# A change to a kernel

A Trainium2 kernel in raw Bass. Each change is traced through the code before it is run; then its result is given, and at the end why.

## The inputs

From the reference program:

~~~python
kernel_name = 'mk_seq_postln_d1_jaxref_r4_1a34f2'
~~~

The reference program's inputs, by name, type and shape:

~~~text
L0_attn_x: float32 [4, 1024, 256]
L0_attn_Wq: float32 [256, 256]
L0_attn_Wk: float32 [256, 256]
L0_attn_Wv: float32 [256, 256]
L0_attn_Wo: float32 [256, 256]
L0_ffn_ln_w: float32 [256]
L0_ffn_ln_b: float32 [256]
L0_ffn_router_w: float32 [256, 8]
L0_ffn_gate_w: float32 [8, 256, 512]
L0_ffn_up_w: float32 [8, 256, 512]
L0_ffn_down_w: float32 [8, 512, 256]
L0_ffn_sh_gate: float32 [256, 512]
L0_ffn_sh_up: float32 [256, 512]
L0_ffn_sh_down: float32 [512, 256]
~~~

## The kernel

This version passes the check below. Parts that the changes do not touch are left out, as marked.

~~~python
from contextlib import ExitStack
import itertools
import concourse.bass as bass
from concourse import mybir
import numpy as np
F32 = mybir.dt.float32
BF16 = mybir.dt.bfloat16
I32 = mybir.dt.int32
ALU = mybir.AluOpType
ACT = mybir.ActivationFunctionType
X = mybir.AxisListType.X
P = 128
BATCH, SEQ, D = 4, 1024, 256
# ... lines 14 to 16 left out
DC = D // P
BLOCK = 512
BT = BLOCK // P
# ... lines 20 to 34 left out
EXPERTS = 8
# ... lines 36 to 48 left out
    def sb(self, name, shape, dtype=F32):
        return self.ctx.enter_context(self.nc.sbuf_tensor(name, shape, dtype))
# ... lines 51 to 105 left out
    last, previous = {}, {}
    for user in users:
        previous[user] = last.get(bank[user])
        last[bank[user]] = user
# ... lines 110 to 257 left out
def project(nc, io, keep, scratch):
# ... lines 259 to 267 left out
    with ExitStack() as ctx:
        b = Bufs(nc, ctx)
        w_qk = b.sb("w_qk", [P, 2, DC, D])
        w_v = b.sb("w_v", [P, DC, D])
        tables = b.sb("tables", [P, 2, 4, BLOCK])
        x_t = b.sb("x_t", [P, BLOCKS, DC, BLOCK])
# ... lines 274 to 290 left out
        x_cols = io["x_cols"].rearrange("(c p) t -> p c t", p=P)
        block = ctx.enter_context(nc.Block())
        @block.sync
        def _(sp):
# ... lines 295 to 305 left out
            sp.dma_start(w_qk[:, 0], io["Wq"].rearrange("(c p) o -> p c o", p=P)).then_inc(wq_in, 16)
            sp.dma_start(tables[:, 0], io["tables"][:, 0]).then_inc(tables_in[0], 16)
            sp.dma_start(w_v[:], io["Wv"].rearrange("(c p) o -> p c o", p=P)).then_inc(wv_in, 16)
            sp.dma_start(w_qk[:, 1], io["Wk"].rearrange("(c p) o -> p c o", p=P)).then_inc(wk_in, 16)
            load_x(1)
            sp.dma_start(tables[:, 1], io["tables"][:, 1]).then_inc(tables_in[1], 16)
            sp.dma_start(keep["wo_t"][:], io["Wo"].rearrange("(c p) o -> p c o", p=P)).then_inc(wo_in, 16)
# ... lines 313 to 326 left out
        def _(pe):
            def pair(k):
                i, which = k // 2, k % 2
                wait(pe, qk_read, k - 1)
                for e in range(2):
                    for c in range(DC):
                        last = nc.tensor.matmul(qk_ps[:, k % 2, e], w_qk[:, which, c, e * P:(e + 1) * P],
                                                x_t[:, i, c], start=(c == 0), stop=(c == DC - 1))
                last.then_inc(qk_done, 1)
            def values(k):
                i, half = k // 2, k % 2
                wait(pe, v_kept, k - 1)
                for t in range(2):
                    for c in range(DC):
                        at = (2 * half + t) * P
                        last = nc.tensor.matmul(v_ps[:, k % 2, t], x_t[:, i, c, at:at + P], w_v[:, c],
                                                start=(c == 0), stop=(c == DC - 1))
# ... lines 344 to 380 left out
                i, half = k // 2, k % 2
                batch, odd = i // 2, i % 2
                act.wait_ge(v_done, k + 1)
                dst = v_all[:, batch * GROUPS:(batch + 1) * GROUPS, odd * BT + 2 * half:odd * BT + 2 * half + 2]
                nc.scalar.copy(dst.rearrange("p g t e -> p t g e"),
                               v_ps[:, k % 2].rearrange("p t (g e) -> p t g e", g=GROUPS)).then_inc(v_kept, 1)
            for k in range(PAIRS):
                high(k)
                late = k == PAIRS - 1
                for n in values_after[k][:2] if late else values_after[k]:
                    keep_v(n)
                mid(k)
            for n in values_after[PAIRS - 1][2:]:
                keep_v(n)
            m.negate(act, first)
        @block.vector
        def _(dve):
            def turn(k):
                i, which = k // 2, k % 2
                dve.wait_ge(qk_done, k + 1)
                wide = [P, 2, BLOCK]
                cos = tables[:, i % 2, 2 * which].unsqueeze(1).to_broadcast(wide)
                sin = tables[:, i % 2, 2 * which + 1].unsqueeze(1).to_broadcast(wide)
                nc.vector.tensor_tensor(cosed[:, k % 2], qk_ps[:, k % 2], cos, ALU.mult)
                wait(dve, rot_ready, k)
                nc.vector.tensor_tensor(sined_ps[:], qk_ps[:, k % 2], sin, ALU.mult).then_inc(qk_read, 1)
            def add(k):
                dve.wait_ge(qk_read, k + 1)
                wait(dve, rest_ready, k - 1)
                wait(dve, high_ready, k - 1)
                nc.vector.tensor_tensor(rot[:, k % 2, 0], cosed[:, k % 2, 0], sined_ps[:, 1], ALU.subtract)
                nc.vector.tensor_tensor(rot[:, k % 2, 1], cosed[:, k % 2, 1], sined_ps[:, 0],
                                        ALU.add).then_inc(rot_ready, 1)
            for k in range(PAIRS):
                if k == 0:
                    dve.wait_ge(tables_in[0], 16)
                if k == 2:
                    dve.wait_ge(tables_in[1], 16)
                turn(k)
                add(k)
            dve.wait_ge(m.wide_made, 1)
            m.reduce(dve, first, range(m.PIECES))
            m.combine(dve, first)
            m.reduce(dve, second, range(m.EARLY))
        @block.gpsimd
        def _(pool):
            nc.gpsimd.memset(keep["ident"][:], 0.0).then_inc(ident_half, 1)
            pool.wait_ge(ident_half, 1)
            nc.gpsimd.affine_select(out=keep["ident"][:], in_=keep["ident"][:], compare_op=ALU.not_equal, fill=1.0,
                                    base=0, pattern=[[-1, P]], channel_multiplier=1).then_inc(ident_made, 1)
            pool.wait_ge(ident_made, 1)
            m.make_masks(pool)
            def subtract_high(k):
                pool.wait_ge(high_ready, k + 1)
                wait(pool, low_ready, k - 1)
                nc.gpsimd.tensor_tensor(rest[:, k % 2], rot[:, k % 2], parts[:, k % RING, 0],
                                        ALU.subtract).then_inc(rest_ready, 1)
            def subtract_mid(k):
                pool.wait_ge(mid_ready, k + 1)
                nc.gpsimd.tensor_tensor(parts[:, k % RING, 2], rest[:, k % 2], parts[:, k % RING, 1],
                                        ALU.subtract).then_inc(low_ready, 1)
            pool.wait_ge(m.k_ones, 1)
            for k in range(PAIRS):
                subtract_high(k)
                if k:
                    subtract_mid(k - 1)
            subtract_mid(PAIRS - 1)
            pool.wait_ge(low_ready, PAIRS)
            m.split_neg(pool, first)
def rope_tables():
    dim = np.arange(0, DK, 2, dtype=np.float32)
    inv_freq = (np.float32(1.0) / np.power(np.float32(THETA), dim / np.float32(DK))).astype(np.float32)
    angle = np.arange(SEQ, dtype=np.float32)[None, :] * inv_freq[:, None]
    pair = np.arange(P) // GROUP % (DK // 2)
    cos, sin = np.cos(angle)[pair], np.sin(angle)[pair]
    scale = np.float32(DK ** -0.5)
    both = np.stack([cos * scale, sin * scale, cos, sin], axis=1).astype(np.float32)
    return np.ascontiguousarray(both.reshape(P, 4, 2, BLOCK).transpose(0, 2, 1, 3))
def rope_order():
    return [(g * GROUP + h) * DK + 2 * j + e
# ... lines 461 to 475 stand in the diff
        self.heads = b.sb("heads_in", [P, 2, BT, GROUPS, GD])
        self.heads_t = b.sb("heads_t", [P, DC, BLOCK])
        self.x1 = b.sb("x1", [P, 2, BT, D])
        self.xf = b.sb("xf", [P, BT, D])
        self.xf_t = b.sb("xf_t", [P, 2, DC, BLOCK])
        self.row = b.sb("row", [P, 2, BT, RECORD])
        self.stats = b.sb("stats", [P, BT, 6])
        self.moments = b.sb("moments", [P, BT, 2])
        self.var_eps = b.sb("var_eps", [P, BT])
        self.rstd = b.sb("rstd", [P, BT])
        self.minus_half = b.sb("minus_half", [P, BT])
        self.top = b.sb("top", [P, BT])
        self.score = b.sb("score", [P, 2, BT])
        self.is_top = b.sb("is_top", [P, BT, EXPERTS])
        self.candidate = b.sb("candidate", [P, BT, EXPERTS])
        self.number = b.sb("number", [P, BT, EXPERTS])
        self.number_i = b.sb("number_i", [P, BT, EXPERTS], I32)
        self.first = b.sb("first", [P, BT])
        self.chosen = b.sb("chosen", [P, BT, EXPERTS])
        self.chosen_bf = b.sb("chosen_bf", [P, BT + 1, EXPERTS], BF16)
        self.rank = b.sb("rank", [P, BT, EXPERTS])
        self.place = b.sb("place", [P, BT])
        self.place_i = b.sb("place_i", [P, 2, BT], I32)
        self.rank_now = b.sb("rank_now", [P, BT])
        self.counts = b.sb("counts", [P, EXPERTS])
        self.before = b.sb("before", [P, P], BF16)
        self.ones = b.sb("ones", [P, P], BF16)
        self.token_i = b.sb("token_i", [P, BT], I32)
        self.token = b.sb("token", [P, 2, BT])
        self.tail_row = b.sb("tail_row", [P, RECORD])
        self.tail_token_i = b.sb("tail_token_i", [P, 1], I32)
        self.lane_i = b.sb("lane_i", [P, EXPERTS], I32)
        self.slot_i = b.sb("slot_i", [P, SLOTS], I32)
        self.ones_e = b.sb("ones_e", [P, EXPERTS])
        self.ffn_in, self.small_in = b.sem("ffn_in"), b.sem("small_in")
        self.res_in = [b.sem("res_in0"), b.sem("res_in1")]
        self.heads_in = [b.sem("heads_in0"), b.sem("heads_in1")]
        self.const_step, self.vec_const = b.sem("const_step"), b.sem("vec_const")
        self.heads_turned, self.heads_t_kept = b.sem("heads_turned"), b.sem("heads_t_kept")
        self.wo_done, self.x1_made, self.xf_made = b.sem("wo_done"), b.sem("x1_made"), b.sem("xf_made")
        self.xf_turned, self.xf_t_kept = b.sem("xf_turned"), b.sem("xf_t_kept")
        self.routed, self.chosen_made, self.ranked, self.placed = (
            b.sem("routed"), b.sem("chosen_made"), b.sem("ranked"), b.sem("placed"))
        self.moments_made, self.rstd_made = b.sem("moments_made"), b.sem("rstd_made")
        self.pool_step = b.sem("pool_step")
        self.top_made, self.tanh_made, self.score_made, self.row_made, self.token_made = (
            b.sem("top_made"), b.sem("tanh_made"), b.sem("score_made"), b.sem("row_made"), b.sem("token_made"))
        self.rows_scattered = [b.sem("rows_scattered0"), b.sem("rows_scattered1")]
        self.sums_scattered = [b.sem("sums_scattered0"), b.sem("sums_scattered1")]
        self.front_step, self.up_done, self.added = b.sem("front_step"), b.sem("up_done"), b.sem("added")
        self.dve_stood, self.pool_stood = b.sem("dve_stood"), b.sem("pool_stood")
        self.front_ps = self.route_ps = None
    def load(self, sp, i, batch, odd):
        wait(sp, self.xf_made, i - 1)
        wait(sp, self.heads_turned, i - 1)
        sp.dma_start(self.res[:, odd], self.x_blocks[i]).then_inc(self.res_in[odd], 16)
        for g in range(GROUPS):
            sp.dma_start(self.heads[:, odd, :, g], self.scratch["heads"][batch * GROUPS + g, odd].rearrange(
                "p (t e) -> p t e", t=BT)).then_inc(self.heads_in[odd], 16)
    def turn_heads(self, pe, i, batch, odd):
        nc = self.nc
        pe.wait_ge(self.heads_in[odd], 16 * GROUPS * (batch + 1))
        wait(pe, self.xf_t_kept, i)
        for c in range(DC):
            for t in range(BT):
                last = nc.tensor.transpose(
                    self.front_ps[:, c, t * P:(t + 1) * P],
                    self.heads[:, odd, t, 2 * c:2 * c + 2].rearrange("p g e -> p (g e)"), self.ident[:])
        last.then_inc(self.heads_turned, 1)
    def times_wo(self, pe, i, batch, odd, tiles=range(BT)):
        nc = self.nc
        pe.wait_ge(self.heads_t_kept, i + 1)
        for t in tiles:
            for c in range(DC):
                last = nc.tensor.matmul(self.front_ps[:, t // 2, t % 2 * D:(t % 2 + 1) * D],
                                        self.heads_t[:, c, t * P:(t + 1) * P], self.wo_t[:, c],
                                        start=(c == 0), stop=(c == DC - 1))
        if t == BT - 1:
            last.then_inc(self.wo_done, 1)
    def turn_xf(self, pe, i, batch, odd):
        nc = self.nc
        pe.wait_ge(self.xf_made, i + 1)
        for c in range(DC):
            for t in range(BT):
                last = nc.tensor.transpose(self.front_ps[:, c, t * P:(t + 1) * P],
                                           self.xf[:, t, c * P:(c + 1) * P], self.ident[:])
        last.then_inc(self.xf_turned, 1)
    def route(self, pe, i, batch, odd):
# ... lines 564 to 573 stand in the diff
        nc = self.nc
        pe.wait_ge(self.chosen_made, i + 1)
        out = self.route_ps[:, self.RANKS:self.RANKS + (BT + 1) * EXPERTS].rearrange("p (t e) -> p t e", e=EXPERTS)
        nc.tensor.matmul(out, self.before[:], self.chosen_bf[:], start=True, stop=False)
        for t in range(BT):
            last = nc.tensor.matmul(out[:, t + 1:], self.ones[:], self.chosen_bf[:, t].unsqueeze(1).to_broadcast(
                [P, BT - t, EXPERTS]), start=False, stop=(t == BT - 1))
        last.then_inc(self.ranked, 1)
    def keep_heads(self, act, copy, i, batch, odd):
        act.wait_ge(self.heads_turned, i + 1)
        wait(act, self.wo_done, i)
        copy(self.heads_t[:], self.front_ps[:]).then_inc(self.heads_t_kept, 1)
    def keep_xf(self, act, copy, i, batch, odd):
        act.wait_ge(self.xf_turned, i + 1)
        wait(act, self.up_done, BT * (i - 1))
        copy(self.xf_t[:, odd], self.front_ps[:]).then_inc(self.xf_t_kept, 1)
    def make_tanh(self, act, i, batch, odd):
        nc = self.nc
        act.wait_ge(self.top_made, i + 1)
        nc.scalar.activation(self.score[:, 0], self.top[:], ACT.Tanh, scale=0.5).then_inc(self.tanh_made, 1)
    def scale_rows(self, act, i, batch, odd):
        nc = self.nc
        act.wait_ge(self.score_made, i + 1)
        wait(act, self.rows_scattered[odd], 16 * BT * batch)
        for t in range(BT):
            last = nc.scalar.activation(self.row[:, odd, t, :D], self.xf[:, t], ACT.Copy, scale=self.score[:, 1, t:t + 1])
        last.then_inc(self.row_made, 1)
    def link(self, dve, i, instruction):
        self.n += 1
        instruction.then_inc(self.front_step, 1)
        dve.wait_ge(self.front_step, self.VEC_STEPS * i + self.n)
    def take_moments(self, dve, i, source):
        nc = self.nc
        for t in range(BT):
            last = nc.vector.bn_stats(self.stats[:, t], source[:, t])
        self.link(dve, i, last)
        stand(dve, self.dve_stood)
        for t in range(BT):
            last = nc.vector.bn_aggr(self.moments[:, t], self.stats[:, t])
        last.then_inc(self.moments_made, 1)
    def add_heads(self, dve, i, batch, odd):
        nc = self.nc
        self.n = 0
        dve.wait_ge(self.wo_done, i + 1)
        dve.wait_ge(self.res_in[odd], 16 * (batch + 1))
        self.link(dve, i, nc.vector.tensor_tensor(
            self.res[:, odd].rearrange("p t d -> p (t d)"), self.front_ps[:].rearrange("p c n -> p (c n)"),
            self.res[:, odd].rearrange("p t d -> p (t d)"), ALU.add))
        wait(dve, self.rstd_made, 2 * i)
        self.take_moments(dve, i, self.res[:, odd])
    def norm_first(self, dve, i, batch, odd):
        nc = self.nc
        dve.wait_ge(self.rstd_made, 2 * i + 1)
        wait(dve, self.added, BT * (i - 1))
        for t in range(BT):
            last = nc.vector.tensor_scalar(self.x1[:, odd, t], self.res[:, odd, t], self.moments[:, t, 0:1],
                                           self.rstd[:, t:t + 1], ALU.subtract, ALU.mult)
        self.link(dve, i, last)
        self.take_moments(dve, i, self.x1[:, odd])
    def scale_second(self, dve, i, batch, odd):
        nc = self.nc
        dve.wait_ge(self.rstd_made, 2 * i + 2)
        wait(dve, self.row_made, i)
        for t in range(BT):
            last = nc.vector.scalar_tensor_tensor(self.xf[:, t], self.x1[:, odd, t], self.moments[:, t, 0:1], self.ln_w[:],
                                                  ALU.subtract, ALU.mult)
        self.link(dve, i, last)
    def shift_second(self, dve, i, batch, odd):
        nc = self.nc
        for t in range(BT):
            last = nc.vector.scalar_tensor_tensor(self.xf[:, t], self.xf[:, t], self.rstd[:, t:t + 1], self.ln_b[:],
                                                  ALU.mult, ALU.add)
        last.then_inc(self.xf_made, 1)
    def choose(self, dve, i, batch, odd):
# ... lines 648 to 654 stand in the diff
        self.link(dve, i, nc.vector.tensor_tensor(self.is_top[:], logits, self.top[:].unsqueeze(2).to_broadcast(wide), ALU.is_ge))
        self.link(dve, i, nc.vector.scalar_tensor_tensor(self.candidate[:], self.is_top[:], -float(EXPERTS), self.number[:],
                                               ALU.mult, ALU.add))
        self.link(dve, i, nc.vector.tensor_reduce(self.first[:], self.candidate[:], X, ALU.min))
        self.link(dve, i, nc.vector.tensor_scalar(self.first[:], self.first[:], float(EXPERTS), None, ALU.add))
        self.link(dve, i, nc.vector.tensor_tensor(self.chosen[:], self.number[:], self.first[:].unsqueeze(2).to_broadcast(wide),
                                        ALU.is_equal))
        wait(dve, self.ranked, i)
        nc.vector.tensor_copy(self.chosen_bf[:, :BT], self.chosen[:]).then_inc(self.chosen_made, 1)
        wait(dve, self.rows_scattered[odd], 16 * BT * batch)
        nc.vector.tensor_copy(self.row[:, odd, :, D], self.token[:, odd]).then_inc(self.token_made, 1)
    def make_score(self, dve, i, batch, odd):
        nc = self.nc
        dve.wait_ge(self.tanh_made, i + 1)
        wait(dve, self.row_made, i)
        nc.vector.tensor_scalar(self.score[:, 1], self.score[:, 0], 0.5, 0.5, ALU.mult, ALU.add).then_inc(self.score_made, 1)
    def find_place(self, dve, i, batch, odd):
        nc = self.nc
        dve.wait_ge(self.ranked, i + 1)
        wide = [P, BT, EXPERTS]
        ranks = self.route_ps[:, self.RANKS:self.RANKS + (BT + 1) * EXPERTS].rearrange("p (t e) -> p t e", e=EXPERTS)
        self.link(dve, i, nc.vector.tensor_tensor(self.rank[:], ranks[:, :BT],
                                        self.counts[:].unsqueeze(1).to_broadcast(wide), ALU.add))
        self.link(dve, i, nc.vector.tensor_tensor(self.counts[:], self.counts[:], ranks[:, BT], ALU.add))
        self.link(dve, i, nc.vector.tensor_tensor(self.rank[:], self.rank[:], self.chosen[:], ALU.mult))
        self.link(dve, i, nc.vector.tensor_reduce(self.rank_now[:], self.rank[:], X, ALU.add))
        self.link(dve, i, nc.vector.scalar_tensor_tensor(self.place[:], self.first[:], float(REGION), self.rank_now[:],
                                               ALU.mult, ALU.add))
        wait(dve, self.rows_scattered[odd], 16 * BT * batch)
        wait(dve, self.sums_scattered[odd], 16 * BT * batch)
        nc.vector.tensor_copy(self.place_i[:, odd], self.place[:]).then_inc(self.placed, 1)
        dve.wait_ge(self.token_made, i + 1)
        self.link(dve, i, nc.vector.tensor_scalar(self.token[:, odd], self.token[:, odd], float(2 * BLOCK), None, ALU.add))
        while self.n < self.VEC_STEPS:
            self.link(dve, i, nc.vector.tensor_copy(self.place[:, :1], self.place[:, 1:2]))
    def make_rstd(self, pool, i, which):
        nc = self.nc
        k = 2 * i + which
        pool.wait_ge(self.moments_made, k + 1)
        stand(pool, self.pool_stood)
        nc.gpsimd.tensor_scalar(self.var_eps[:], self.moments[:, :, 1], EPS, None, ALU.add).then_inc(self.pool_step, 1)
        pool.wait_ge(self.pool_step, k + 1)
        nc.gpsimd.tensor_tensor(self.rstd[:], self.var_eps[:], self.minus_half[:], ALU.pow).then_inc(self.rstd_made, 1)
    def make_consts(self, pool):
        nc = self.nc
        nc.gpsimd.memset(self.minus_half[:], -0.5).then_inc(self.const_step, 1)
        nc.gpsimd.memset(self.ones[:], 1.0).then_inc(self.const_step, 1)
        nc.gpsimd.memset(self.before[:], 1.0).then_inc(self.const_step, 1)
        nc.gpsimd.iota(self.number_i[:], pattern=[[0, BT], [1, EXPERTS]], base=0,
                       channel_multiplier=0).then_inc(self.const_step, 1)
        nc.gpsimd.iota(self.token_i[:], pattern=[[P, BT]], base=0, channel_multiplier=1).then_inc(self.const_step, 1)
        nc.gpsimd.iota(self.tail_token_i[:], pattern=[[0, 1]], base=TOKENS, channel_multiplier=1).then_inc(self.const_step, 1)
        nc.gpsimd.iota(self.lane_i[:], pattern=[[REGION, EXPERTS]], base=0, channel_multiplier=1).then_inc(self.const_step, 1)
        nc.gpsimd.iota(self.slot_i[:], pattern=[[1, SLOTS]], base=0, channel_multiplier=0).then_inc(self.const_step, 1)
# ... lines 709 to 715 stand in the diff
                                pattern=[[1, P]], channel_multiplier=-1).then_inc(self.const_step, 1)
        pool.wait_ge(self.const_step, self.CONSTS)
    def start_vector(self, dve):
        nc = self.nc
        nc.vector.memset(self.counts[:], 0.0).then_inc(self.vec_const, 1)
        nc.vector.memset(self.chosen_bf[:], 0.0).then_inc(self.vec_const, 1)
        dve.wait_ge(self.vec_const, 2)
        dve.wait_ge(self.const_step, self.CONSTS)
        dve.wait_ge(self.small_in, 16 * 3)
        for odd in range(2):
            nc.vector.tensor_scalar(self.token[:, odd], self.token_i[:], float(odd * BLOCK), None,
                                    ALU.add).then_inc(self.vec_const, 1)
# ... lines 728 to 734 stand in the diff
        sp.dma_start(self.sh_up[:], io["sh_up"].rearrange("(c p) n -> p c n", p=P)).then_inc(self.ffn_in, 16)
def attend(nc, io, keep, scratch):
    ident, v_all, m, f = keep["ident"], keep["v_all"], keep["maxima"], keep["front"]
    OPEN = {"turn_heads": (UNITS - 2, 8), "times_wo": (UNITS - 2, 9), "norm": (UNITS - 1, 0), "scale": (UNITS - 1, 3),
            "turn_xf": (UNITS - 1, 7), "route": (UNITS - 1, 9)}
    RING = Unit.RING
    steps, places = m.steps, m.places
    STEPS = len(steps)
    DIAGONAL = [s for s, (c, mt, _) in enumerate(steps) if mt >= BT * c]
    k_stack, q_stack, normed = m.k_stack, m.q_stack, m.normed
    with ExitStack() as ctx:
        b = Bufs(nc, ctx)
        probs = b.sb("probs", [P, RING, GROUP, BLOCK])
        v_ones = b.sb("v_ones", [P, RING, SEQ_TILES, GROUP, 2 * DK])
        out_t = b.sb("out_t", [P, 2, BLOCK])
        recip = b.sb("recip", [P, 2, BT, GROUP])
        heads_out = b.sb("heads_out", [P, 2, BT, GROUP, DK])
        scores_ps = b.ps("scores_ps", [P, 2, 2, BLOCK])
        out_ps = b.ps("out_ps", [P, BLOCK])
        v_filled, v_grouped = b.sem("v_filled"), b.sem("v_grouped")
        scores_done, exp_done, masked = b.sem("scores_done"), b.sem("exp_done"), b.sem("masked")
        pv_done, out_copied = b.sem("pv_done"), b.sem("out_copied")
        out_turned, recip_done = b.sem("out_turned"), b.sem("recip_done")
        heads_stored = [b.sem("heads_stored0"), b.sem("heads_stored1")]
        pool_stood = m.pool_stood
        f.front_ps, f.route_ps = m.max_ps[:, :DC], m.max_ps[:, 0]
        block = ctx.enter_context(nc.Block())
        @block.sync
        def _(sp):
            def load(u):
                if not u.exists():
                    return
                wait(sp, scores_done, 2 * STEPS * (u.i - 2))
                m.load(sp, u, range(m.STACK_DMAS))
            def store_heads(u, c):
                if isinstance(u.i, int) and u.i < 0:
                    return
                sp.wait_ge(normed, 2 * u.i + c + 1)
                sp.dma_start(scratch["heads"][u.i, c],
                             heads_out[:, c].rearrange("p t h d -> p (t h d)")).then_inc(heads_stored[c], 16)
            def step(u):
                load(u.ahead(2))
                store_heads(u.ahead(-1), 1)
                store_heads(u, 0)
                m.send_neg(sp, u.ahead(1))
                if u.i == GROUPS + 2:
                    for c in range(2):
                        sp.wait_ge(heads_stored[c], 16 * GROUPS)
                    f.load_shared(sp)
                    f.load(sp, 0, 0, 0)
                    f.load(sp, 1, 0, 1)
            each_unit(step)
            store_heads(Unit.number(UNITS - 1), 1)
            for c in range(2):
                sp.wait_ge(heads_stored[c], 16 * UNITS)
        @block.tensor
        def _(pe):
            def score(u, s, pair):
                c, mt, n0 = steps[s]
                if s == 0 and pair == 0:
                    pe.wait_ge(m.neg_loaded, 16 * PARTS * (u.i + 1))
                wait(pe, exp_done, 2 * (STEPS * u.i + s) + pair - 1)
                for k in range(2):
                    h = 2 * pair + k
                    last = nc.tensor.matmul(scores_ps[:, pair, k, n0:],
                                            k_stack[:ROWS_MAX, u.slot, h, mt * P:(mt + 1) * P],
                                            q_stack[:ROWS_MAX, u.slot, h, c * BLOCK + n0:(c + 1) * BLOCK],
                                            start=True, stop=True)
                last.then_inc(scores_done, 1)
            def times_v(u, s):
                if isinstance(u.i, int) and u.i < 0:
                    return
                c, mt, n0 = steps[s]
                if s == 0:
                    pe.wait_ge(v_grouped, u.i + 1)
                if mt == 0:
                    wait(pe, out_copied, 2 * u.i + c)
                if s in DIAGONAL:
                    pe.wait_ge(masked, len(DIAGONAL) * u.i + DIAGONAL.index(s) + 1)
                else:
# ... lines 815 to 971 left out
def feed(nc, io, keep, scratch, out):
# ... lines 973 to 975 left out
    sh_gate, sh_up, x1, xf_t, place_i = f.sh_gate, f.sh_up, f.x1, f.xf_t, f.place_i
# ... lines 977 to 983 left out
    with ExitStack() as ctx:
# ... lines 985 to 1011 left out
        front_ps = b.ps("front_ps", [P, DC, BLOCK])
# ... lines 1013 to 1029 left out
        f.front_ps, f.route_ps = front_ps, hidden_ps
        block = ctx.enter_context(nc.Block())
        gate_copied, up_copied, act_stood = b.sem("gate_copied"), b.sem("up_copied"), b.sem("act_stood")
        gate_now = f.heads[:].rearrange("p o t g e -> p o (t g e)").rearrange("p o (c n) -> p o c n", c=DC)
        up_now = f.res[:].rearrange("p o t d -> p o (t d)").rearrange("p o (c n) -> p o c n", c=DC)
# ... lines 1035 to 1040 left out
        def _(sp):
            sp.dma_start(sh_down[:], io["sh_down"].rearrange("(c p) n -> p c n", p=P)).then_inc(down_in, 16)
# ... lines 1043 to 1080 left out
        def _(pe):
            def gate(i, n, odd):
                pe.wait_ge(xf_t_kept, i + 1)
                wait(pe, silu_made, IC * i + n - 1)
                for c in range(DC):
                    last = nc.tensor.matmul(gate_ps[:, n % 2], sh_gate[:, c, n * P:(n + 1) * P], xf_t[:, odd, c],
                                            start=(c == 0), stop=(c == DC - 1))
                last.then_inc(gate_done, 1)
            def up(i, n, odd):
                wait(pe, hidden_made, IC * i + n - 1)
                for c in range(DC):
                    last = nc.tensor.matmul(up_ps[:, n % 2], sh_up[:, c, n * P:(n + 1) * P], xf_t[:, odd, c],
                                            start=(c == 0), stop=(c == DC - 1))
# ... lines 1094 to 1108 left out
            def turn_rows(j):
# ... lines 1110 to 1116 left out
                for c in range(DC):
# ... lines 1118 to 1120 left out
            def expert_gate(j):
# ... lines 1122 to 1126 left out
                for n in range(IC):
                    for c in range(DC):
                        last = nc.tensor.matmul(gate_ps[:, j % 2, n * P:(n + 1) * P],
                                                gate_now[:, j % 2, c, n * P:(n + 1) * P],
                                                rows_t[:, j % 2, c * P:(c + 1) * P],
                                                start=(c == 0), stop=(c == DC - 1))
                last.then_inc(gate_done, 1)
            def expert_up(j):
# ... lines 1135 to 1138 left out
                for n in range(IC):
                    for c in range(DC):
                        last = nc.tensor.matmul(up_ps[:, j % 2, n * P:(n + 1) * P],
                                                up_now[:, j % 2, c, n * P:(n + 1) * P],
                                                rows_t[:, j % 2, c * P:(c + 1) * P],
                                                start=(c == 0), stop=(c == DC - 1))
# ... lines 1145 to 1203 left out
        def _(act):
# ... lines 1205 to 1223 left out
            def load_weights(e):
                for name in ("gate", "up"):
                    act.dma_start(keep[name][:, e], io[f"{name}_w"][e].rearrange(
                        "(c p) n -> p c n", p=P)).then_inc(keep["weights_in"], 16)
            def load_down(e):
                act.dma_start(keep["down"][:, e], io["down_w"][e].rearrange("(c p) n -> p c n", p=P)).then_inc(
# ... lines 1230 to 1451 left out
def layer(nc, io, out):
    scratch = {
        "qk": [nc.dram_tensor(f"{n}_parts", [UNITS, PARTS, GD, SEQ], BF16).ap() for n in "qk"],
        "heads": nc.dram_tensor("heads_rows", [UNITS, 2, P, BT * GD], F32).ap(),
        "rows": nc.dram_tensor("expert_rows", [EXPERTS * REGION, RECORD], F32).ap(),
        "sums": nc.dram_tensor("expert_sums", [EXPERTS * REGION, D], F32).ap(),
    }
    with ExitStack() as ctx:
        b = Bufs(nc, ctx)
        keep = {
            "ident": b.sb("ident", [P, P]),
            "wo_t": b.sb("wo_t", [P, DC, D]),
# ... lines 1464 to 1470 left out
        keep["gate"] = b.sb("gate_sb", [P, EXPERTS, DC, INNER])
        keep["up"] = b.sb("up_sb", [P, EXPERTS, DC, INNER])
# ... lines 1473 to 1475 left out
        with ExitStack() as banks_ctx:
            keep["maxima"].max_ps = Bufs(nc, banks_ctx).ps("max_ps", [P, Maxima.BANKS, BLOCK])
            project(nc, io, keep, scratch)
            keep["front"] = Front(nc, io, keep, scratch, b)
            attend(nc, io, keep, scratch)
        feed(nc, io, keep, scratch, out)
_INPUTS = {
    "x": "L0_attn_x", "Wq": "L0_attn_Wq", "Wk": "L0_attn_Wk", "Wv": "L0_attn_Wv", "Wo": "L0_attn_Wo",
    "ln_w": "L0_ffn_ln_w", "ln_b": "L0_ffn_ln_b", "router_w": "L0_ffn_router_w", "gate_w": "L0_ffn_gate_w",
# ... lines 1485 to 1487 left out
def kernel(**inputs):
# ... lines 1489 to 1501 left out
    io = {name: nc.dram_tensor(f"in_{name}", a.shape, mybir.dt.from_np(a.dtype), kind="ExternalInput").ap()
          for name, a in arrays.items()}
    out = nc.dram_tensor("out", [TOKENS + P, D], F32, kind="ExternalOutput").ap()
    layer(nc, io, out)
    result = run_bass_kernel_spmd(nc, [{f"in_{name}": a for name, a in arrays.items()}], core_ids=[0])
    return result.results[0]["out"][:TOKENS].reshape(shape)
~~~

## The check

Each version is built for the chip and then run in the instruction-level simulator with its race detector on. The run must end, and the outputs must be finite and agree with the reference within bounds. A version can fail by a data race, a semaphore race, a deadlock, NaN or inf, wrong values, a read of memory that it has not written, or a refusal by the build. The simulator fills memory that was never written with NaN and refuses most reads of bytes that still belong to an earlier tile. The race detector takes semaphore waits and drains, with what follows from them, as order. Queue order serves between TensorE's matmuls and transposes, except in the row-tile case below; on another engine it does not order a compute instruction's write after an earlier compute instruction's read, whatever the distance. It also counts as data races, when nothing orders them, two engines on one PSUM bank and 32-partition quadrant, reads included; two matmuls from different row tiles of one tiling mode into one bank and quadrant; and two Pool instructions in which different Q7 cores both read or both write the same 16 partitions, the cores being counted from each operand's start partition. A wait on an engine's compute instruction covers its earlier compute instructions. Most reads of SBUF or PSUM bytes last written under another tensor's name are refused, padding included.

## Change 1, to the kernel above

~~~diff
--- before.py
+++ after.py
@@ -461,15 +461,17 @@
             for e in range(2) for g in range(GROUPS) for j in range(DK // 2) for h in range(GROUP)]
 class Front:
     RANKS = P
+    QUAD = 32
     VEC_STEPS = 16
-    CONSTS = 14
+    CONSTS = 15
     def __init__(self, nc, io, keep, scratch, b):
         self.nc, self.io, self.scratch, self.ident, self.wo_t = nc, io, scratch, keep["ident"], keep["wo_t"]
         self.x_blocks = io["x"].rearrange("(n t p) d -> n p t d", t=BT, p=P)
         self.n = 0
         self.sh_gate = b.sb("sh_gate_sb", [P, DC, INNER])
         self.sh_up = b.sb("sh_up_sb", [P, DC, INNER])
-        self.router = b.sb("router_sb", [P, DC, EXPERTS])
+        self.router = b.sb("router_sb", [P, DC, self.QUAD])
+        self.logits = b.sb("logits", [P, BT, self.QUAD])
         self.ln_w = b.sb("ln_w_sb", [P, D])
         self.ln_b = b.sb("ln_b_sb", [P, D])
         self.res = b.sb("res", [P, 2, BT, D])
@@ -564,10 +566,11 @@
         nc = self.nc
         pe.wait_ge(self.xf_t_kept, i + 1)
         wait(pe, self.placed, i)
-        for t in range(BT):
-            for c in range(DC):
-                last = nc.tensor.matmul(self.route_ps[:, t * EXPERTS:(t + 1) * EXPERTS],
-                                        self.xf_t[:, odd, c, t * P:(t + 1) * P], self.router[:, c],
+        for c in range(DC):
+            tokens = self.xf_t[:, odd, c].rearrange("p (t n) -> p t n", t=BT)
+            for q in range(0, P, self.QUAD):
+                last = nc.tensor.matmul(self.route_ps[q:q + self.QUAD, :P].rearrange("p (t n) -> p t n", t=BT),
+                                        self.router[:, c], tokens[:, :, q:q + self.QUAD],
                                         start=(c == 0), stop=(c == DC - 1))
         last.then_inc(self.routed, 1)
     def count_ranks(self, pe, i, batch, odd):
@@ -648,7 +651,8 @@
         nc = self.nc
         dve.wait_ge(self.routed, i + 1)
         wait(dve, self.tanh_made, i)
-        logits = self.route_ps[:, :BT * EXPERTS].rearrange("p (t e) -> p t e", e=EXPERTS)
+        self.link(dve, i, nc.vector.transpose(self.logits[:].rearrange("p t q -> p (t q)"), self.route_ps[:, :P]))
+        logits = self.logits[:, :, :EXPERTS]
         wide = [P, BT, EXPERTS]
         nc.vector.tensor_reduce(self.top[:], logits, X, ALU.max).then_inc(self.top_made, 1)
         dve.wait_ge(self.top_made, i + 1)
@@ -709,7 +713,8 @@
         nc.gpsimd.memset(self.ones_e[:], 1.0).then_inc(self.const_step, 1)
         nc.gpsimd.memset(self.tail_row[:], 0.0).then_inc(self.const_step, 1)
         nc.gpsimd.memset(self.row[:], 0.0).then_inc(self.const_step, 1)
-        pool.wait_ge(self.const_step, 11)
+        nc.gpsimd.memset(self.router[:], 0.0).then_inc(self.const_step, 1)
+        pool.wait_ge(self.const_step, 12)
         nc.gpsimd.tensor_copy(self.tail_row[:, D:D + 1], self.tail_token_i[:]).then_inc(self.const_step, 1)
         nc.gpsimd.tensor_copy(self.number[:], self.number_i[:]).then_inc(self.const_step, 1)
         nc.gpsimd.affine_select(out=self.before[:], in_=self.before[:], compare_op=ALU.is_gt, fill=0.0, base=0,
@@ -728,7 +733,8 @@
         dve.wait_ge(self.vec_const, 4)
     def load_shared(self, sp):
         io = self.io
-        sp.dma_start(self.router[:], io["router_w"].rearrange("(c p) n -> p c n", p=P)).then_inc(self.small_in, 16)
+        sp.wait_ge(self.const_step, self.CONSTS)
+        sp.dma_start(self.router[:, :, :EXPERTS], io["router_w"].rearrange("(c p) n -> p c n", p=P)).then_inc(self.small_in, 16)
         sp.dma_start(self.ln_w[:], io["ln_w"].partition_broadcast(P)).then_inc(self.small_in, 16)
         sp.dma_start(self.ln_b[:], io["ln_b"].partition_broadcast(P)).then_inc(self.small_in, 16)
         sp.dma_start(self.sh_gate[:], io["sh_gate"].rearrange("(c p) n -> p c n", p=P)).then_inc(self.ffn_in, 16)
~~~

### Trace

1. The diff, hunk by hunk.
   - Hunk 1: `QUAD = 32`; `CONSTS` 14 to 15; `router` grows from [P, 2, 8] to [P, 2, 32]; a new SBUF tensor `logits` [P, 4, 32]. `VEC_STEPS = 16` stands as context.
   - Hunk 2: `route` makes experts the output rows, in four 32-partition quadrants of `route_ps[:, :P]`, with `c` outer and `q` inner.
   - Hunk 3: `choose` gains a linked `nc.vector.transpose` from PSUM to `self.logits`; later reads take `logits[:, :, :8]`.
   - Hunk 4: `make_consts` zeroes `router` on Pool; the middle wait goes from 11 to 12.
   - Hunk 5: `load_shared` waits for `const_step` 15, then loads columns 0 to 7 of `router`.

2. Space: `router` grows by 2 × 24 × 4 = 192 bytes per partition, and `logits` adds 4 × 32 × 4 = 512. The growth is 704 bytes; the total cannot be formed from the printed lines.

3. Does `const_step` reach 15? The memsets of `minus_half`, `ones` and `before` give 3, and the five iotas give 8. `ones_e`, `tail_row` and `row` give 11, and `router` gives 12. The wait at 12 therefore covers all of these. Two copies and one `affine_select` give 15, which equals `CONSTS`.

4. Who writes `router` before the matmul reads it? The memset writes all 2 × 32 columns. `sp.wait_ge(self.const_step, self.CONSTS)` puts the DMA after it, and the DMA writes columns 0 to 7. `start_vector` waits `small_in` for 48, and the PE waits on work that the vector engine does after that. Columns 8 to 31 hold zeros, so no NaN comes from them. Could the new sync wait lock up? `make_consts` itself waits only on its own increments, but its place in Pool's stream is left out, so nothing is concluded there.

5. Is the new matmul legal and right? The stationary operand is `router[:, c]`, K = 128 and M = 32. The moving operand is `tokens[:, :, q:q+32]`, 4 × 32 = 128 columns. The output starts at partition 0, 32, 64 or 96, and so selects a column tile; K = 128 gives one row tile. Opening four groups with `start=(c == 0)` while `c` is outer raises a question: does the start at q = 32 clear the bits for q = 0? The Trainium skill's PSUM page makes the zero region bank × written quadrants and calls groups in different quadrants independent. Each quadrant gets one start at c = 0 and one accumulate at c = 1.

6. Does it collide with the ranks? Columns 0 to 127 are written, and `RANKS = P` starts the ranks at 128. The start clears only bits there, and `wait(pe, self.placed, i)` comes after block i-1's ranks have been read. Other uses of `hidden_ps` in `feed` are left out.

7. The transpose: PSUM row q+e, column 32t+n holds expert e for token 128t+q+n. Transposing each 32×32 block puts it at partition q+n, column 32t+e. So `logits[p, t, e]` is the logit of token 128t+p, as before. `dve.wait_ge(self.routed, i + 1)` orders the PSUM read after the last matmul, and the vector engine can read PSUM.

8. The transpose is ordered before `tensor_reduce` only through `link`, so its counter needs a count. `link` raises `self.n`, increments `front_step` and waits for `VEC_STEPS * i + n`. Per block, before the change:
   - `add_heads` sets n = 0; the addition gives 1, `take_moments` 2;
   - `norm_first` gives 3, its `take_moments` 4; `scale_second` gives 5;
   - `choose`: `is_top` 6, `candidate` 7, `first` reduced 8, `first` shifted 9, `chosen` 10;
   - `find_place`: `rank` 11, `counts` 12, `rank` times `chosen` 13, `rank_now` 14, `place` 15, `token` 16.

   `top_made`, `chosen_made`, `token_made`, `placed` and `xf_made` are separate semaphores. The total is exactly 16, and `while self.n < self.VEC_STEPS` added no filler. There was no slack.

9. After the change, the transpose is n = 6 and `token` is n = 17. The filler loop cannot take one away. Block 0 runs correctly: increments and waits both go 1 to 17, and the transpose waits for 6. At the end of block 0 `front_step` is 17.

10. Block 1: `add_heads` sets n = 0. The `tensor_tensor` that writes `self.res[:, 1]` carries the 18th increment, while `link` waits for 16 × 1 + 1 = 17. That value was already reached by block 0's `token` instruction, so the wait passes without the addition having finished.

11. Does another wait close the gap before `bn_stats` reads `source[:, t]`, which is `self.res[:, odd]`? Between them stands only `wait(dve, self.rstd_made, 2 * i)`, that is 2 at i = 1, raised by Pool's work on block 0. `stand(dve, self.dve_stood)` comes only after the `bn_stats` link. The Trainium skill's VectorE page says the per-op drain does not make a same-engine read after write safe. So `bn_stats` reads bytes with no order after their write.

12. The same lag runs through the block: `bn_stats` carries increment 19 but waits for 18, so `bn_aggr` is not held for the last statistics by that wait. In block 2 the lag is two, and by block 7 it is seven. The transpose in block 1 waits for 22 with its own increment at 23, so `tensor_reduce` may read `logits` too early as well.

13. Is it a semaphore race? All increments of `front_step` shown come from one engine, and value 17 is always met by the same instruction, which was itself waited for in block 0. The wait is definite but one too low; what is left is unordered memory access. No wait asks for more than the increments supply, so this counter causes no lock-up.

14. Weighing: the routing layout, zero columns, constants count and PSUM regions all close. The seventeenth link against `VEC_STEPS = 16` does not, and on every schedule it removes the order between the residual addition and `bn_stats` in block 1. The hidden place of `make_consts` is only a possibility. The forecast is a data race on `res` in SBUF on the vector engine.

Verdict before the run: it fails with a data race (chance of passing: 3 in 100).

### Result

The version failed with a data race.

~~~text
RaceCondition: Single-core race (core 0)
READ(res) without proper synchronization with prior op WRITE(res) which is DVE instruction #1061, but this READ is only synchronized with DVE instructions through #1060.
Prior Instruction I-14568 : DVE TensorTensor wait:S[res_in1]>=16 out=[dt.float32@res_set+1024:[[2048, 128], [1, 1024]]] in=[dt.float32@front_ps_set:[[1024, 128], [1, 1024]], dt.float32@res_set+1024:[[2048, 128], [1, 1024]]] op=AluOpType.add  update:S[front_step]++1
Current Instruction I-14571 : DVE BNStats wait:S[rstd_made]>=2 out=[dt.float32@stats_set:[[24, 128], [1, 6]]] in=[dt.float32@res_set+1024:[[2048, 128], [1, 256]]] 
~~~

## Trying a fix

Steps 8 to 11 found it. The message's WRITE, DVE instruction #1061, is block 1's residual addition into res; the READ is BNStats at res offset 1024, ordered only through #1060. Its link waits for 17, its own increment being the 18th. VEC_STEPS must not be below the 17 links of a block; the patch sets it to 17.

~~~diff
--- before.py
+++ after.py
@@ -463,5 +463,5 @@
     RANKS = P
     QUAD = 32
-    VEC_STEPS = 16
+    VEC_STEPS = 17
     CONSTS = 15
     def __init__(self, nc, io, keep, scratch, b):
~~~

With 17 as base, block i's links wait for 17i + n, exactly their own increments, so the addition, the statistics and the transpose are each waited for. The filler loop still adds nothing, and no wait exceeds the supply in printed lines. Remaining risks are a left-out use of front_step with 16 written out, the new sync wait on const_step, and the column-tiled routing with its PSUM transpose. Chance of passing: 85 in 100.

The patched version passed the check.

The patched version passed, so the race on `res` is gone and no second fault shows in the simulator; it was not run on a chip. The patch cures the fault: it restores the original rule of one exact wait per link and gives up no part of the change. The printed lines show no other place to mend. The forecast's left-out use of `front_step` was a guess, and the pass shows no harm from one.

## Why change 1 failed

The rule comes from the code: `link` waits for `VEC_STEPS * i + n`, so a block must make exactly `VEC_STEPS` links. Before the change five links up to `scale_second`, five in `choose` and six in `find_place` gave 16, and each wait asked for its own instruction's increment. That equality alone ordered the addition before `bn_stats`.

The Trainium skill's VectorE page says same-engine order does not make a read after a write safe, but it measured stale data at a tile's tail and in a directly following scalar, and the blamed `bn_stats` reads the first 256 of 1024 columns. Chip harm is therefore likeliest in adjacent short pairs that lose their wait too, such as `is_top` to `candidate` (not run).

The trace in hindsight. Steps 8 to 11 decided it, and they hold. Step 12's figures recount: `bn_stats` 19 against 18, the transpose 23 against 22; the repair removes that lag as well. Steps 2, 4 and 6 rested partly on left-out lines: the space total, the place of `make_consts` and of the vector start, and the other uses of `hidden_ps`. The patched version's pass settles those, and the transposed routing of steps 5 and 7, for the simulator only.

To carry over. When a change adds a linked instruction to a loop whose semaphore waits are computed as a per-trip constant times the trip number, recount the increments per trip against that constant. A padding loop can make up a shortfall but cannot absorb an excess, and the first trip still looks right.
